# A change to a kernel

A Trainium2 kernel in Tile for eight cores. Each change is traced through the code before it is run; then its result is given, and at the end why.

## The inputs

From the reference program:

~~~python
kernel_name = 'mk_decoder_preln_d1_seqx_r2_f0b5b6'
~~~

The reference program's inputs, by name, type and shape, before any split over the cores:

~~~text
x: bfloat16 [2, 2048, 512]
ctx_1024: bfloat16 [2, 77, 512]
L0_attn_W_q: bfloat16 [512, 512]
L0_attn_W_k: bfloat16 [512, 512]
L0_attn_W_v: bfloat16 [512, 512]
L0_attn_W_o: bfloat16 [512, 512]
L0_ffn_weights: bfloat16 [512, 512]
L0_ffn_scale: bfloat16 [512]
L0_ffn_bias: bfloat16 [512]
~~~

## The kernel

This version passes the check below.

~~~python
import ml_dtypes
import numpy as np
import concourse.bass as bass
from concourse import mybir
B, S, D, H, DK, FC = 2, 2048, 512, 16, 32, 77
EPS = 1e-5
GELU_A = 0.044715
GELU_C = 1.5957691216057308
RC = 4.25
NPT = 18
NQ = 256
XCH = ((0, 0, 512), (1, 0, 512), (2, 0, 512), (3, 0, 256), (3, 256, 256))
OWNER = {0: (0, 0), 1: (0, 256), 2: (1, 0), 3: (1, 256), 4: (2, 0), 5: (2, 256), 6: (3, 0), 7: (4, 0)}
LAST = len(XCH) - 1
BLOCKS = [(0, (0, 1)), (1, (0, 1)), (0, (2,)), (1, (2,)), (0, (3,)), (1, (3,)), (2, (0, 1, 2, 3)), (3, (0, 1, 2, 3))]
BLOCKS += [(c, (4, 5)) for c in range(4)] + [(c, (6, 7)) for c in range(4)] + [(c, tuple(range(8))) for c in range(4, 8)]
def input_shard_spec():
    heads = (("core_b", "hbm"), None)
    return {
        "x": ("core_a", None, None),
        "ctx_1024": ("core_a", None, None),
        "L0_attn_W_q": heads,
        "L0_attn_W_k": heads,
        "L0_attn_W_v": heads,
    }
def _tables():
    inv = 1.0 / 10000.0 ** (np.arange(0, DK, 2, dtype=np.float32) / DK)
    ang = np.arange(S, dtype=np.float32)[None, :] * inv[:, None].astype(np.float32)
    cos = np.repeat(np.cos(ang), 2, axis=0)
    sin = np.repeat(np.sin(ang), 2, axis=0)
    sin[0::2] *= -1.0
    t = np.stack([np.tile(cos, (4, 1)), np.tile(sin, (4, 1))], axis=1)
    t = t.reshape(128, 2, 4, 512).transpose(2, 0, 1, 3)
    return np.ascontiguousarray(t).astype(np.float16)
class Clock:
    LAT = 0.2
    def __init__(self):
        self.t = {"pe": 0.0, "act": 0.0, "dve": 0.0, "pool": 0.0}
        self.mode = None
    def op(self, eng, cost, ready=0.0):
        start = max(self.t[eng], ready + self.LAT)
        self.t[eng] = start + cost
        return self.t[eng]
    def pe(self, cols, mode, ready=0.0):
        start = max(self.t["pe"] + (0.11 if mode != self.mode else 0.0), ready + self.LAT)
        self.mode = mode
        self.t["pe"] = start + cols / 1950.0
        return self.t["pe"]
def kernel(tc, ins, outs):
    nc = tc.nc
    bf, f32, f16, i32 = mybir.dt.bfloat16, mybir.dt.float32, mybir.dt.float16, mybir.dt.int32
    AF, ALU, ET = mybir.ActivationFunctionType, mybir.AluOpType, mybir.EngineType
    x, ctx = ins["x"], ins["ctx_1024"]
    out = outs[0]
    group = [list(range(8))]
    ck = Clock()
    rope_d = nc.inline_tensor(_tables(), name="rope_tables")
    cst = np.zeros((128, 256), np.float32)
    cst[:, :128] = np.eye(128)
    cst[np.arange(128), 128 + (np.arange(128) ^ 1)] = 1.0
    cst_d = nc.inline_tensor(cst.astype(ml_dtypes.bfloat16), name="const_mats")
    pid_pe = nc.tensor.partition_id()
    pid_sp = nc.sync.partition_id()
    slot0 = nc.tensor.snap((pid_pe // 4) * 4)
    tok0 = nc.sync.snap((pid_sp % 4) * 128)
    tok0s = nc.sync.snap((pid_sp % 4) * 64)
    with (
        tc.manual_schedule(engines={ET.PE, ET.Activation, ET.DVE, ET.Pool, ET.SP}),
        tc.sbuf_pool(name="const", bufs=1) as cp,
        tc.sbuf_pool(name="xin", bufs=2) as xp,
        tc.sbuf_pool(name="work", bufs=2) as wp,
        tc.sbuf_pool(name="once", bufs=1) as w1,
        tc.sbuf_pool(name="big", bufs=4) as bp,
        tc.sbuf_pool(name="od", bufs=4) as odp,
        tc.sbuf_pool(name="pt", bufs=NPT // 2) as pp,
        tc.psum_pool(name="ops", bufs=1) as ops,
        tc.psum_pool(name="mps", bufs=2) as mps,
    ):
        sps_pool = tc.psum_pool(name="sps", bufs=1)
        sps = sps_pool.__enter__()
        V_, A_, G_, T_ = nc.vector, nc.scalar, nc.gpsimd, nc.tensor
        xg = [bp.tile([128, 4, 512], bf, name="xg") for grp in range(4)]
        rope = [cp.tile([128, 2, 512], f16, name=f"rope{grp}") for grp in range(4)]
        cmat = cp.tile([128, 256], bf, name="cmat")
        ident, pswap = cmat[:, 0:128], cmat[:, 128:256]
        wraw = {nm: cp.tile([128, 512], bf, name=f"w{nm}") for nm in ("q", "k", "v")}
        A_.preload_act_table_set("natural_log_exp_and_others")
        def load_w(nm):
            nc.sync.dma_start(out=wraw[nm][:], in_=ins[f"L0_attn_W_{nm}"][:, :])
        for n in range(4):
            nc.sync.dma_start(out=xg[0][:, n, :], in_=x[0, n * 128 : (n + 1) * 128, :])
            if n == 0:
                nc.sync.dma_start(out=cmat[:], in_=cst_d[:, :])
        load_w("q")
        load_w("k")
        nc.sync.dma_start(out=rope[0][:], in_=rope_d[0])
        load_w("v")
        for grp in range(1, 4):
            nc.sync.dma_start(
                out=xg[grp][:],
                in_=x[0, grp * 512 : (grp + 1) * 512, :].rearrange("(n p) d -> p n d", p=128),
            )
            nc.sync.dma_start(out=rope[grp][:], in_=rope_d[grp])
        wo_raw = cp.tile([128, 4, 512], bf, name="wo_raw")
        nc.sync.dma_start(out=wo_raw[:], in_=ins["L0_attn_W_o"][:, :].rearrange("(n p) d -> p n d", p=128))
        wf_raw = cp.tile([128, 4, 512], bf, name="wf_raw")
        nc.sync.dma_start(out=wf_raw[:], in_=ins["L0_ffn_weights"][:, :].rearrange("(n p) d -> p n d", p=128))
        ctx_sb = cp.tile([FC, 512], bf, name="ctx_sb")
        nc.sync.dma_start(out=ctx_sb[:], in_=ctx[0, :, :])
        fscale = cp.tile([128, 4], bf, name="fscale")
        with nc.allow_non_contiguous_dma("small per-row scale"):
            nc.sync.dma_start(out=fscale[:], in_=ins["L0_ffn_scale"][:].rearrange("(n p) -> p n", p=128))
        biasb = cp.tile([128, 512], bf, name="biasb")
        nc.sync.dma_start(out=biasb[:], in_=ins["L0_ffn_bias"][:].unsqueeze(0).to_broadcast([128, 512]))
        xown = []
        for j, (grp, qo, nq) in enumerate(XCH):
            n = nq // 4
            t = cp.tile([n, 512], bf, name=f"xown{j}")
            off = tok0 if n == 128 else tok0s
            nc.sync.dma_start(out=t[:], in_=x[0, bass.ds(off + grp * 512 + qo, n), :])
            xown.append(t)
        dummy = cp.tile([128, 512], bf, name="dummy")
        V_.memset(dummy[:], 0.5)
        epsc = cp.tile([128, 1], f32, name="epsc")
        V_.memset(epsc[:], EPS)
        ones = cp.tile([128, 32], bf, name="ones")
        V_.memset(ones[:], 1.0)
        neghalf = cp.tile([128, 4], f32, name="neghalf")
        G_.memset(neghalf[:], -0.5)
        wtile = ops.tile([128, 2, NQ], f32, name="O")
        def warm(n):
            for _ in range(n):
                T_.matmul(wtile[:].rearrange("p a b -> p (a b)"), dummy[:, 0:128], dummy[:], start=True, stop=True)
        warm(8)
        xT = [cp.tile([128, 4, 512], bf, name=f"xT{grp}") for grp in range(4)]
        KT = [cp.tile([128, 512], bf, name=f"K{g}") for g in range(4)]
        QT = [cp.tile([128, 512], bf, name=f"Q{g}") for g in range(4)]
        V = [cp.tile([128, 4, 128], bf, name=f"V{grp}") for grp in range(4)]
        mv = [cp.tile([128, 4, 2], f32, name=f"mv{grp}") for grp in range(4)]
        nb = [cp.tile([128, 4], f32, name=f"nb{grp}") for grp in range(4)]
        rs = [cp.tile([128, 4], f32, name=f"rs{grp}") for grp in range(4)]
        def stats(grp, lo, hi):
            st = wp.tile([128, 2, 6], f32, name="st")
            for n in range(lo, hi):
                V_.bn_stats(st[:, n - lo, :], xg[grp][:, n, :])
            for n in range(lo, hi):
                V_.bn_aggr(mv[grp][:, n, :], st[:, n - lo, :])
        wT = {}
        def score_tile(three):
            return sps.tile([128, 3, 512], f32, name="s3") if three else sps.tile([128, 2, 512], f32, name="s2")
        def wtrans(nm):
            ps = score_tile(nm == "q")
            v = ps[:, 0:2, :].rearrange("p a b -> p (a b)").rearrange("p (d n) -> p d n", n=256)
            for dt in range(4):
                T_.matmul(v[:, dt, :], wraw[nm][:, dt * 128 : (dt + 1) * 128], cmat[:], start=True, stop=True)
            wT[nm] = cp.tile([128, 4, 256], bf, name=f"wT{nm}")
            return v, wT[nm]
        def ln_exp(grp, lo, hi):
            lv = wp.tile([128, 4], f32, name="lv")
            A_.activation(lv[:, lo:hi], mv[grp][:, lo:hi, 1], AF.Ln, bias=epsc[:, 0:1])
            A_.activation(rs[grp][:, lo:hi], lv[:, lo:hi], AF.Exp, scale=-0.5)
        xh = {}
        st23 = cp.tile([128, 2, 6], f32, name="st23")
        def normalise_x(eng, grp, n):
            t = wp.tile([128, 512], bf, name=f"xh{n % 2}")
            if eng is V_:
                V_.tensor_scalar(t[:], xg[grp][:, n, :], mv[grp][:, n, 0:1], rs[grp][:, n : n + 1], ALU.subtract, ALU.mult)
            else:
                G_.tensor_scalar(t[:], xg[grp][:, n, :], rs[grp][:, n : n + 1], nb[grp][:, n : n + 1], ALU.mult, ALU.add)
            xh[grp, n] = t
        def neg_mean_rstd(grp, lo, hi):
            G_.tensor_tensor(out=nb[grp][:, lo:hi], in0=mv[grp][:, lo:hi, 0], in1=rs[grp][:, lo:hi], op=ALU.mult)
            G_.tensor_scalar(nb[grp][:, lo:hi], nb[grp][:, lo:hi], -1.0, 0.0, ALU.mult, ALU.add)
        def group_rstd(grp, lo, hi):
            ve = wp.tile([128, 4], f32, name="ve")
            G_.tensor_scalar(ve[:, lo:hi], mv[grp][:, lo:hi, 1], 1.0, EPS, ALU.mult, ALU.add)
            G_.tensor_tensor(out=rs[grp][:, lo:hi], in0=ve[:, lo:hi], in1=neghalf[:, lo:hi], op=ALU.pow)
            neg_mean_rstd(grp, lo, hi)
        def rope_add(grp, t, dst, sl):
            r = wp.tile([128, 2, 256], bf, name="tt")
            V_.tensor_tensor(out=r[:], in0=t, in1=rope[grp][:, :, sl], op=ALU.mult)
            V_.tensor_tensor(out=dst[:, sl], in0=r[:, 0, :], in1=r[:, 1, :], op=ALU.add)
        def project(nm, t, grp, sl):
            for half in range(2):
                for dt in range(4):
                    T_.matmul(t[:, half, :], wT[nm][:, dt, half * 128 : half * 128 + 128], xT[grp][:, dt, sl], start=dt == 0, stop=dt == 3)
        def bank(t, i):
            return t[:, i, :].rearrange("p (a b) -> p a b", a=2)
        ha, hb = slice(0, 256), slice(256, 512)
        stats(0, 0, 2)
        ln_exp(0, 0, 2)
        psq, tq = wtrans("q")
        V_.bn_stats(st23[:, 0, :], xg[0][:, 2, :])
        normalise_x(V_, 0, 0)
        normalise_x(V_, 0, 1)
        A_.activation(tq[:], psq, AF.Copy)
        x01 = mps.tile([128, 2, 4, 128], bf, name="m")
        for n in range(2):
            for dt in range(4):
                T_.transpose(x01[:, n, dt, :], xh[0, n][:, dt * 128 : (dt + 1) * 128], ident)
        psk, tk = wtrans("k")
        A_.activation(tk[:], psk, AF.Copy)
        warm(3)
        V_.bn_stats(st23[:, 1, :], xg[0][:, 3, :])
        for n in range(2):
            V_.bn_aggr(mv[0][:, 2 + n, :], st23[:, n, :])
        group_rstd(0, 2, 4)
        for n in range(2):
            V_.tensor_copy(xT[0][:, :, n * 128 : (n + 1) * 128], x01[:, n, :, :])
        t2 = score_tile(True)
        t3 = score_tile(False)
        project("q", bank(t2, 0), 0, ha)
        normalise_x(V_, 0, 2)
        normalise_x(V_, 0, 3)
        rope_add(0, bank(t2, 0), QT[0], ha)
        project("k", bank(t3, 0), 0, ha)
        x23 = mps.tile([128, 2, 4, 128], bf, name="m")
        for n in range(2):
            for dt in range(4):
                T_.transpose(x23[:, n, dt, :], xh[0, 2 + n][:, dt * 128 : (dt + 1) * 128], ident)
        A_.activation(xT[0][:, :, 256:512].rearrange("p d (n t) -> p n d t", n=2), x23[:], AF.Copy)
        rope_add(0, bank(t3, 0), KT[0], ha)
        stats(1, 0, 2)
        group_rstd(1, 0, 2)
        ck.t.update(pe=0.0, act=0.0, dve=1.5, pool=1.5)
        k_ready = [0.0] + [1e9] * 7
        q_ready = [0.0] + [1e9] * 7
        v_ready = [1e9] * 8
        s_ready = [0.0, 0.0, 2.5] + [1e9] * 5
        psum = {"free": 0.0, "last": 0.0}
        def released(e):
            psum["free"], psum["last"] = psum["last"], e
            return e
        def evac(cost, e):
            return released(ck.op("dve", cost, e))
        def rotary_q(grp):
            p1 = mps.tile([128, 512], f32, name="m")
            for dt in range(4):
                if dt == 2:
                    yield 0.0, 1024, "hold"
                T_.matmul(p1[:], wT["q"][:, dt, 0:128], xT[grp][:, dt, :], start=dt == 0, stop=dt == 3)
                e = ck.pe(512, "f")
            ps = wp.tile([128, 512], bf, name="p1s")
            V_.tensor_copy(ps[:], p1[:])
            e = evac(0.65, e)
            t1 = wp.tile([128, 512], bf, name="t1")
            V_.tensor_tensor(out=t1[:], in0=ps[:], in1=rope[grp][:, 0, :], op=ALU.mult)
            ck.op("dve", 0.4)
            yield e, 512
            p2 = mps.tile([128, 512], f32, name="m")
            T_.matmul(p2[:], pswap, ps[:], start=True, stop=True)
            e = ck.pe(512, "f", e)
            t2 = wp.tile([128, 512], bf, name="t2")
            V_.tensor_tensor(out=t2[:], in0=p2[:], in1=rope[grp][:, 1, :], op=ALU.mult)
            e = evac(0.65, e)
            V_.tensor_tensor(out=QT[grp][:], in0=t1[:], in1=t2[:], op=ALU.add)
            e = ck.op("dve", 0.45)
            q_ready[2 * grp] = q_ready[2 * grp + 1] = e
        def v_half(hg):
            grp, o = hg // 2, 2 * (hg % 2)
            yield 0.0, 512
            ps = mps.tile([128, 2, 128], f32, name="m")
            for n in range(2):
                if n:
                    yield 0.0, 512, "hold"
                for dt in range(4):
                    T_.matmul(ps[:, n, :], xT[grp][:, dt, (o + n) * 128 : (o + n + 1) * 128], wT["v"][:, dt, :], start=dt == 0, stop=dt == 3)
                e = ck.pe(512, "f")
            V_.tensor_copy(V[grp][:, o : o + 2, :], ps[:])
            v_ready[hg] = evac(0.4, e)
        def rstd_of(hg):
            grp, o = hg // 2, 2 * (hg % 2)
            stats(grp, o, o + 2)
            group_rstd(grp, o, o + 2)
            s_ready[hg] = ck.op("pool", 1.3, ck.op("dve", 1.4))
        def normalised(hg, eng):
            grp, o = hg // 2, 2 * (hg % 2)
            for n in range(o, o + 2):
                normalise_x(eng, grp, n)
                e = ck.op("dve", 0.35, s_ready[hg]) if eng is V_ else ck.op("pool", 0.75, s_ready[hg])
            return e
        def turned(hg, e):
            grp, o = hg // 2, 2 * (hg % 2)
            yield e, 512
            ps = mps.tile([128, 4, 256], bf, name="m")
            for n in range(2):
                if n:
                    yield e, 512, "hold"
                for dt in range(4):
                    T_.transpose(ps[:, dt, n * 128 : (n + 1) * 128], xh[grp, o + n][:, dt * 128 : (dt + 1) * 128], ident)
                e2 = ck.pe(512, "f", e)
            V_.tensor_copy(xT[grp][:, :, o * 128 : o * 128 + 256], ps[:])
            x_ready[hg] = evac(0.65, e2)
        def rotated(nm, hg, pool):
            grp, o = hg // 2, 2 * (hg % 2)
            sl = slice(o * 128, o * 128 + 256)
            dst = KT[grp] if nm == "k" else QT[grp]
            if pool is mps:
                yield x_ready[hg], 1024
            else:
                yield x_ready[hg], 1024, "hold"
            pk = pool.tile([128, 2, 256], f32, name="m" if pool is mps else "O")
            for half in range(2):
                if half:
                    yield 0.0, 1024, "hold"
                for dt in range(4):
                    T_.matmul(pk[:, half, :], wT[nm][:, dt, half * 128 : half * 128 + 128], xT[grp][:, dt, sl], start=dt == 0, stop=dt == 3)
                e = ck.pe(1024, "f", x_ready[hg])
            rope_add(grp, pk[:], dst, sl)
            e = ck.op("dve", 0.65, e)
            if pool is mps:
                released(e)
            (k_ready if nm == "k" else q_ready)[hg] = ck.op("dve", 0.3)
        def keys(hg):
            yield from rotated("k", hg, mps)
        x_ready = [0.0] * 8
        def first_task():
            yield 0.3, 1024
            pk = mps.tile([128, 2, 256], f32, name="m")
            project("k", pk, 0, hb)
            e = ck.pe(2048, "f")
            rope_add(0, pk[:], KT[0], hb)
            evac(0.65, e)
            k_ready[1] = ck.op("dve", 0.3, e)
            e2 = normalised(2, G_)
            yield 0.3, 1024, "hold"
            pq = ops.tile([128, 2, NQ], f32, name="O")
            project("q", pq, 0, hb)
            e = ck.pe(2048, "f")
            rope_add(0, pq[:], QT[0], hb)
            q_ready[1] = ck.op("dve", 0.95, e)
            rstd_of(3)
            yield from turned(2, e2)
            n3 = normalised(3, G_)
            yield from rotated("k", 2, ops)
            yield from turned(3, n3)
            yield from rotated("k", 3, ops)
            rstd_of(4)
            yield from rotated("q", 2, mps)
            n4 = normalised(4, G_)
            yield from rotated("q", 3, ops)
            yield 0.0, 512
            ps = mps.tile([128, 4, 128], bf, name="m")
            for dt in range(4):
                T_.transpose(ps[:, dt, :], wraw["v"][:, dt * 128 : (dt + 1) * 128], ident)
            wT["v"] = cp.tile([128, 4, 128], bf, name="wTv")
            V_.tensor_copy(wT["v"][:], ps[:])
            e = evac(0.4, ck.pe(512, "f"))
            rstd_of(5)
            yield e, 0
            yield from v_half(0)
            yield from v_half(1)
            yield from turned(4, n4)
            n5 = normalised(5, G_)
            yield from v_half(2)
            yield from keys(4)
            rstd_of(6)
            yield from v_half(3)
            yield from turned(5, n5)
            n6 = normalised(6, G_)
            yield from v_half(4)
            yield from keys(5)
            rstd_of(7)
            yield from turned(6, n6)
            n7 = normalised(7, G_)
            yield from v_half(5)
            yield from keys(6)
            yield from turned(7, n7)
            yield from v_half(6)
            yield from keys(7)
            yield from v_half(7)
        def q_task(grp):
            yield 0.0, 1024
            yield from rotary_q(grp)
        late = {}
        def evac_t(dst, src, cols):
            V_.tensor_copy(dst, src)
            return evac(0.065 + cols * 0.52 / 1000, ck.t["pe"])
        def wo_task():
            woT = bp.tile([128, 4, 512], bf, name="xg")
            for g in range(4):
                yield 0.0, 512
                ps = mps.tile([128, 4, 128], bf, name="m")
                for m in range(4):
                    T_.transpose(ps[:, m, :], wo_raw[:, m, g * 128 : (g + 1) * 128], ident)
                ck.pe(512, "f")
                evac_t(woT[:, g, :], ps[:].rearrange("p a b -> p (a b)"), 512)
            late["woT"] = woT
        def wf_task():
            sg = bp.tile([128, 4, 512], bf, name="xg")
            sm = cp.tile([128, 4], f32, name="sgm")
            sst = cp.tile([128, 4, 6], f32, name="sst")
            smv = cp.tile([128, 4, 2], f32, name="smv")
            fs = cp.tile([128, 4], f32, name="fs32")
            V_.tensor_copy(fs[:], fscale[:])
            for n in range(4):
                G_.tensor_scalar(sg[:, n, :], wf_raw[:, n, :], 0.0, 2.0, ALU.is_ge, ALU.mult)
                e = ck.op("pool", 2.1)
                yield e, 0
            for n in range(4):
                V_.bn_stats(sst[:, n, :], sg[:, n, :])
                ck.op("dve", 0.65)
                yield ck.t["dve"], 0
            for n in range(4):
                V_.bn_aggr(smv[:, n, :], sst[:, n, :])
            V_.tensor_copy(sm[:], smv[:, :, 0])
            for n in range(4):
                V_.tensor_scalar(sg[:, n, :], sg[:, n, :], sm[:, n : n + 1], fs[:, n : n + 1], ALU.subtract, ALU.mult)
                e = ck.op("dve", 0.33)
                if n % 2:
                    yield ck.t["dve"], 0
            wfT = bp.tile([128, 4, 512], bf, name="xg")
            for dt in range(4):
                yield e, 512
                ps = mps.tile([128, 4, 128], bf, name="m")
                for n in range(4):
                    T_.transpose(ps[:, n, :], sg[:, n, dt * 128 : (dt + 1) * 128], ident)
                ck.pe(512, "f")
                evac_t(wfT[:, dt, :], ps[:].rearrange("p a b -> p (a b)"), 512)
            late["wfT"] = wfT
        def ctx_task():
            cm = cp.tile([FC, 1], f32, name="cm")
            cc = w1.tile([FC, 512], bf, name="cc")
            V_.tensor_reduce(out=cm[:], in_=ctx_sb[:], axis=mybir.AxisListType.X, op=ALU.add)
            V_.tensor_scalar(cm[:], cm[:], 1.0 / 512.0, None, ALU.mult)
            V_.tensor_scalar(cc[:], ctx_sb[:], cm[:, 0:1], None, ALU.subtract)
            yield ck.op("dve", 1.2), 512
            cT = cp.tile([128, 4, FC], bf, name="cT")
            ps = mps.tile([128, 4, 128], bf, name="m")
            for dt in range(4):
                T_.transpose(ps[:, dt, 0:FC], cc[:, dt * 128 : (dt + 1) * 128], ident[0:FC, 0:FC])
            ck.pe(512, "f")
            evac_t(cT[:], ps[:, :, 0:FC], 4 * FC)
            late["cT"] = cT
        fin = {}
        def tmp(shape, dt, final, name):
            return (fin["pool"] if final else mps).tile(shape, dt, name=name if final else "m")
        def row_rstd(src, n):
            st = wp.tile([128, 6], f32, name="lst")
            V_.bn_stats(st[:n], src)
            m = wp.tile([128, 2], f32, name="lmv")
            V_.bn_aggr(m[:n], st[:n])
            e = ck.op("dve", 0.75)
            r = wp.tile([128, 1], f32, name="lrs")
            ve = wp.tile([128, 1], f32, name="lve")
            G_.tensor_scalar(ve[:n], m[:n, 1:2], 1.0, EPS, ALU.mult, ALU.add)
            G_.tensor_tensor(out=r[:n], in0=ve[:n], in1=neghalf[:n, 0:1], op=ALU.pow)
            return r, ck.op("pool", 0.9, e)
        def transposed(src, n, final):
            ps = tmp([128, 4, 128], bf, final, "fxt")
            for dt in range(4):
                T_.transpose(ps[:, dt, :n], src[:n, dt * 128 : (dt + 1) * 128], ident[:n, :n])
            e = ck.pe(512, "f")
            xt = wp.tile([128, 4, 128], bf, name="lxt")
            if final:
                A_.activation(xt[:, :, :n], ps[:, :, :n], AF.Copy)
            else:
                V_.tensor_copy(xt[:, :, :n], ps[:, :, :n])
                e = evac(0.4, e)
            return xt, e
        def tail(j, rcv, ready, final):
            grp, qo, nq = XCH[j]
            n = nq // 4
            if not final:
                yield ready, 1024
            wo = tmp([128, 512], f32, final, "fwo")
            if final:
                T_.matmul(wo[:n], ident[:n, :n], xown[j][:], start=True, stop=False)
                warm_tail(2)
            for g in range(4):
                if g == 2 and not final:
                    yield 0.0, 1024, "hold"
                T_.matmul(wo[:n], rcv[:, bass.ds(slot0 + g, 1), :], late["woT"][:, g, :], start=g == 0 and not final, stop=g == 3)
                e = ck.pe(512, "f", ready)
            x1 = wp.tile([128, 512], bf, name="x1")
            if final:
                A_.activation(x1[:n], wo[:n], AF.Copy)
                r, er = row_rstd(wo[:n], n)
                warm_tail(2)
            else:
                V_.tensor_tensor(out=x1[:n], in0=wo[:n], in1=xown[j][:], op=ALU.add)
                e = evac(0.65, e)
                r, er = row_rstd(x1[:n], n)
            yield e, 512
            xt, e = transposed(x1, n, final)
            if final:
                warm_tail(1)
            yield e, 400
            hp = tmp([128, FC], f32, final, "fsm")
            for dt in range(4):
                T_.matmul(hp[:n], xt[:, dt, :n], late["cT"][:, dt, :], start=dt == 0, stop=dt == 3)
            e = ck.pe(400, "f", e)
            g = wp.tile([128, FC], bf, name="g")
            if final or fin.get("gelu"):
                A_.activation(g[:n], hp[:n], AF.Gelu_apprx_tanh, scale=r[:n, 0:1])
                e = max(e, er) + 0.5
                released(e)
            else:
                h = wp.tile([128, FC], f32, name="h")
                V_.tensor_scalar(h[:n], hp[:n], r[:n, 0:1], None, ALU.mult)
                evac(0.15, max(e, er))
                u = wp.tile([128, FC], f32, name="u")
                V_.tensor_tensor(out=u[:n], in0=h[:n], in1=h[:n], op=ALU.mult)
                V_.scalar_tensor_tensor(out=u[:n], in0=u[:n], scalar=1.0 / GELU_A, in1=h[:n], op0=ALU.add, op1=ALU.mult)
                e = ck.op("dve", 0.5)
                while ck.t["act"] < e and not state.get("drain"):
                    yield max(e - 2.5, ck.t["pe"] + 0.15), 0
                A_.activation(u[:n], u[:n], AF.Exp, scale=-GELU_C * GELU_A)
                e = ck.op("act", 0.15, e)
                V_.tensor_scalar(u[:n], u[:n], 1.0, None, ALU.add)
                V_.reciprocal(u[:n], u[:n])
                V_.tensor_tensor(out=g[:n], in0=u[:n], in1=h[:n], op=ALU.mult)
                e = ck.op("dve", 1.0, e)
            if final:
                op = tmp([128, 512], f32, final, "fop")
                T_.matmul(op[:n], ident[:n, :n], x1[:n], start=True, stop=False)
                warm_tail(3)
            yield e, 128
            gp = tmp([128, 128], bf, final, "fsm")
            T_.transpose(gp[:FC, :n], g[:n], ident[:n, :n])
            gT = wp.tile([128, 128], bf, name="gT")
            V_.tensor_copy(gT[:FC, :n], gp[:FC, :n])
            e = evac(0.15, ck.pe(128, "f", e))
            yield e, 512
            if not final:
                op = tmp([128, 512], f32, final, "fop")
            T_.matmul(op[:n], gT[:FC, :n], ctx_sb[:], start=not final, stop=True)
            e = ck.pe(512, "f", e)
            x2 = wp.tile([128, 512], bf, name="x2")
            if final:
                A_.activation(x2[:n], op[:n], AF.Copy)
                r, er = row_rstd(op[:n], n)
                warm_tail(2)
            else:
                V_.tensor_tensor(out=x2[:n], in0=op[:n], in1=x1[:n], op=ALU.add)
                e = evac(0.65, e)
                r, er = row_rstd(x2[:n], n)
            yield e, 512
            xt, e = transposed(x2, n, final)
            if final:
                warm_tail(1)
            yield e, 1024
            yp = tmp([128, 512], f32, final, "fwo")
            for dt in range(4):
                if dt == 2:
                    yield 0.0, 1024, "hold"
                T_.matmul(yp[:n], xt[:, dt, :n], late["wfT"][:, dt, :], start=dt == 0, stop=dt == 3)
                e = ck.pe(512, "f", e)
            y = wp.tile([128, 512], bf, name="y")
            V_.scalar_tensor_tensor(out=y[:n], in0=yp[:n], scalar=r[:n, 0:1], in1=biasb[:n], op0=ALU.mult, op1=ALU.add)
            evac(0.65, max(e, er))
            V_.tensor_scalar(y[:n], y[:n], 100.0, -100.0, ALU.min, ALU.max)
            yo = xp.tile([n, 512], bf, name=f"yo{n}")
            V_.tensor_tensor(out=yo[:], in0=x2[:n], in1=y[:n], op=ALU.add)
            ck.op("dve", 0.6)
            ev = (xp if n == 64 else w1).tile([n, 8, 512], bf, name=f"ev{n}")
            with tc.collective(replica_groups=group, shared_outs=[ev[:]], sems=1) as cc:
                cc.remote_dma_broadcast_einops(ev[:], yo[:], remote_sem=cc.sems[0], repeat="R p f -> S p R f")
                cc.wait_inc(cc.sems[0], 16, acquire=[ev[:]])
            t0 = grp * 512 + qo
            for b in range(2):
                nc.sync.dma_start(out=out[b, t0 : t0 + nq, :].rearrange("(r p) f -> p r f", p=n), in_=ev[:, 4 * b : 4 * b + 4, :])
        def warm_tail(k):
            if "warm" not in fin:
                fin["warm"] = fin["pool"].tile([128, 512], f32, name="fwarm")
            for _ in range(k):
                T_.matmul(fin["warm"][:], dummy[:, 0:128], dummy[:], start=True, stop=True)
        def pool_reciprocal(o, e):
            z = odp.tile([128, NQ], f32, name="rz")
            t = w1.tile([128, NQ], f32, name="rt")
            V_.tensor_scalar(z[:].bitcast(i32), o.bitcast(i32), 0x7FFFFFFF, None, ALU.bitwise_xor)
            e = ck.op("dve", 0.33, e)
            mul = lambda a, b, c: G_.tensor_tensor(out=a, in0=b, in1=c, op=ALU.mult)
            mul(t[:], o, z[:])
            G_.tensor_scalar(t[:], t[:], 1.0, -2.0 * RC, ALU.mult, ALU.add)
            mul(z[:], z[:], t[:])
            mul(t[:], o, z[:])
            G_.tensor_scalar(t[:], t[:], 1.0, 2.0 * RC * RC, ALU.mult, ALU.add)
            mul(z[:], z[:], t[:])
            return z, ck.op("pool", 3.5, e)
        snd = {}
        def normalise(c, o, e):
            X, off = OWNER[c]
            n = XCH[X][2] // 4
            if X not in snd:
                snd[X] = xp.tile([128, 8, n], bf, name=f"snd{n}")
            dst = [snd[X][:, lo + off // n : lo + (off + NQ) // n, :].rearrange("p a b -> p (a b)") for lo in (0, 4)]
            if c < 5:
                w, e = pool_reciprocal(o[:, 1, :], e)
                G_.tensor_tensor(out=w[:], in0=o[:, 0, :], in1=w[:], op=ALU.mult)
                for d in dst:
                    G_.tensor_scalar(d, w[:], -1.0 / RC**4, 0.0, ALU.mult, ALU.add)
                e = ck.op("pool", 1.5, e)
            else:
                r = w1.tile([128, NQ], f32, name="rcp")
                if X < LAST:
                    V_.reciprocal(r[:], o[:, 1, :])
                    e = ck.op("dve", 1.7, e)
                else:
                    lr = w1.tile([128, NQ], f32, name="lr")
                    A_.activation(lr[:], o[:, 1, :], AF.Ln)
                    A_.activation(r[:], lr[:], AF.Exp, scale=-1.0)
                    A_.preload_act_table_set("gelu_apprx_tanh_and_others")
                    fin["gelu"] = True
                V_.tensor_tensor(out=dst[0], in0=o[:, 0, :], in1=r[:], op=ALU.mult)
                V_.tensor_copy(dst[1], dst[0])
                e = ck.op("dve", 0.55, e)
            return e
        def exchange(X, e):
            n = XCH[X][2] // 4
            rcv = xp.tile([128, 8, n], bf, name=f"rcv{n}")
            with tc.collective(replica_groups=group, shared_outs=[rcv[:]], sems=1) as cc:
                cc.remote_dma_broadcast_einops(rcv[:], snd[X][:], remote_sem=cc.sems[0], rearrange="R p S f -> S p R f")
                cc.wait_inc(cc.sems[0], 16, acquire=[rcv[:]])
            tasks.append(tail(X, rcv, e + 2.5, X == LAST))
        tasks = [first_task(), q_task(2), wo_task(), ctx_task(), wf_task(), q_task(3)]
        Ptile, exp_end = {}, {}
        avq = []
        state = {"O": None, "o_free": 0.0, "width": 1}
        od, begun = {}, set()
        left = {X: sum(len(k) for c, k in BLOCKS if OWNER[c][0] == X) for X in range(len(XCH))}
        parts = {c: sum(1 for d, _ in BLOCKS if d == c) for c, _ in BLOCKS}
        active = []
        def heads():
            while len(active) < state["width"] and tasks:
                advance([tasks.pop(0), None], new=True)
            held = [a for a in active if len(a[1]) > 2]
            return held or active
        def advance(a, new=False):
            try:
                a[1] = next(a[0])
                if new:
                    active.append(a)
            except StopIteration:
                if not new:
                    active.remove(a)
        def ready_at(a):
            w = a[1]
            return w[0] if len(w) > 2 or w[1] == 0 else max(w[0], psum["free"])
        def av_ready(c, kp, first, last):
            e = max(exp_end[c, kp], v_ready[kp])
            return max(e, state["o_free"]) if first else e
        def emit_av():
            c, kp, first, last = avq.pop(0)
            e = av_ready(c, kp, first, last)
            X, off = OWNER[c]
            if first:
                state["O"] = ops.tile([128, 2, NQ], f32, name="O")
            O = state["O"]
            kg = kp // 2
            for which in range(2):
                for f in range(2):
                    kn = 2 * (kp % 2) + f
                    for h in range(4):
                        lhsT = V[kg][:, kn, 32 * h : 32 * h + 32] if which == 0 else ones[:]
                        T_.matmul(
                            O[32 * h : 32 * h + 32, which, :], lhsT, Ptile[c, kp, h][:, f, :],
                            start=first and f == 0 and which == 0, stop=last and f == 1, tile_position=(0, 32 * h), skip_group_check=True,
                        )
                    e2 = ck.pe(NQ, "c", e)
            if not last:
                left[X] -= 1
                return
            left[X] -= 1
            if X == LAST:
                exchange(X, normalise(c, O, e2))
                return
            if c not in od:
                od[c] = odp.tile([128, 2, NQ], f32, name="od")
            if c in begun:
                V_.tensor_tensor(out=od[c][:], in0=O[:], in1=od[c][:], op=ALU.add)
            else:
                V_.tensor_copy(od[c][:], O[:])
            begun.add(c)
            state["o_free"] = e2 = ck.op("dve", 0.65, e2)
            parts[c] -= 1
            if parts[c] == 0:
                e2 = normalise(c, od[c], e2)
            if left[X] == 0:
                exchange(X, e2)
        def fill(limit):
            kind = None
            while True:
                now = ck.t["pe"]
                if now >= limit:
                    return
                hs = heads()
                slack = SLACK
                fit = [a for a in hs if ready_at(a) + ck.LAT <= now + 0.05 and now + a[1][1] / 1950.0 + 0.1 <= limit + slack]
                av_ok = avq and av_ready(*avq[0]) + ck.LAT <= now + 0.05 and now + 0.64 <= limit + slack
                if kind == "av" and len(avq) <= AVMAX + 2:
                    fit = [a for a in fit if a[1][1] == 0 or len(a[1]) > 2]
                if kind == "f" and len(avq) <= AVMAX + 2:
                    av_ok = False
                if av_ok and len(avq) > AVMAX:
                    emit_av()
                    kind = "av"
                elif fit:
                    kind = "f" if fit[0][1][1] else kind
                    advance(fit[0])
                elif av_ok:
                    kind = "av"
                    emit_av()
                else:
                    nxt = [ready_at(a) for a in hs] + ([av_ready(*avq[0])] if avq else [])
                    nxt = [v for v in nxt if now < v + ck.LAT < limit]
                    if not nxt:
                        return
                    ck.t["pe"] = min(nxt) + ck.LAT
        SLACK, AVMAX = 0.6, 5
        hist = []
        units = []
        for c, kps in BLOCKS:
            for kp in kps:
                for h in range(4):
                    units.append((c, kp, h, kp == kps[0], kp == kps[-1]))
        u1, nbatch = 0, 0
        while u1 < len(units):
            u0, size = u1, 2 if nbatch % 2 else 3
            u1, nbatch = u0 + size, nbatch + 1
            state["width"] = 2 if u0 >= 100 else 1
            batch = units[u0:u1]
            while True:
                need = max(max(k_ready[kp], q_ready[c]) for c, kp, _, _, _ in batch)
                now = ck.t["pe"]
                if need <= now + 0.3:
                    break
                hs = heads()
                if hs and ready_at(hs[0]) <= now + 0.05 and (need > 1e8 or now + hs[0][1][1] / 1950.0 <= need + 0.3):
                    advance(hs[0])
                elif avq and av_ready(*avq[0]) <= now and now + 0.65 <= need:
                    emit_av()
                else:
                    ck.t["pe"] = min([need] + [ready_at(a) for a in hs[:1] if ready_at(a) > now + 0.05])
            nb_ = len(batch)
            s = score_tile(size == 3)
            sv = s[:].rearrange("p b (f n) -> p b f n", f=2)
            for f in range(2):
                for i, (c, kp, h, _, _) in enumerate(batch):
                    kn, qo = 2 * (kp % 2) + f, NQ * (c % 2)
                    T_.matmul(
                        sv[:, i, f, :], KT[kp // 2][32 * h : 32 * h + 32, kn * 128 : (kn + 1) * 128], QT[c // 2][32 * h : 32 * h + 32, qo : qo + NQ],
                        start=True, stop=True, tile_position=(32 * h, 0),
                    )
            e = ck.pe(2 * NQ, "r", hist[-2] if len(hist) > 1 else 0.0)
            pt = pp.tile([128, size, 2, NQ], bf, name=f"pt_{size}")
            A_.activation(pt[:, :nb_], sv[:, :nb_], AF.Exp, scale=DK ** -0.5)
            e = ck.op("act", 0.051 + 0.4267 * nb_, e)
            hist.append(e)
            for i, (c, kp, h, first, last) in enumerate(batch):
                Ptile[c, kp, h] = pt[:, i]
                if h == 3:
                    exp_end[c, kp] = e
                    avq.append((c, kp, first, last))
            while len(avq) > (NPT * 5) // 8 - 3:
                if v_ready[avq[0][1]] > 1e8:
                    advance(heads()[0])
                else:
                    emit_av()
            if u1 >= len(units):
                break
            fill(hist[-2] + ck.LAT if len(hist) > 1 else ck.t["pe"])
        state["drain"] = True
        sps_pool.__exit__(None, None, None)
        fin_pool = tc.psum_pool(name="fps", bufs=1)
        fin["pool"] = fin_pool.__enter__()
        while avq:
            fit = [a for a in heads() if len(a[1]) > 2 or ready_at(a) <= ck.t["pe"]]
            if fit and av_ready(*avq[0]) > ck.t["pe"]:
                advance(fit[0])
            else:
                emit_av()
        while heads():
            advance(min(heads(), key=ready_at))
        fin_pool.__exit__(None, None, None)
~~~

## The check

Each version is built for the chip and then run in the instruction-level simulator with its race detector on. The run must end, and the outputs must be finite and agree with the reference within bounds. A version can fail by a data race, a semaphore race, a deadlock, NaN or inf, wrong values, a read of memory that it has not written, or a refusal by the build. The simulator fills memory that was never written with NaN and refuses most reads of bytes that still belong to an earlier tile. Tile gives a tile its slot at its first write; tiles of one tag take their slots in the order in which the code first writes them, while other ready work may be reordered; a deadlock over slots is found when the kernel is built.

## Change 1, to the kernel above

~~~diff
--- before.py
+++ after.py
@@ -466,7 +466,6 @@
             wo = tmp([128, 512], f32, final, "fwo")
             if final:
                 T_.matmul(wo[:n], ident[:n, :n], xown[j][:], start=True, stop=False)
-                warm_tail(2)
             for g in range(4):
                 if g == 2 and not final:
                     yield 0.0, 1024, "hold"
@@ -476,15 +475,12 @@
             if final:
                 A_.activation(x1[:n], wo[:n], AF.Copy)
                 r, er = row_rstd(wo[:n], n)
-                warm_tail(2)
             else:
                 V_.tensor_tensor(out=x1[:n], in0=wo[:n], in1=xown[j][:], op=ALU.add)
                 e = evac(0.65, e)
                 r, er = row_rstd(x1[:n], n)
             yield e, 512
             xt, e = transposed(x1, n, final)
-            if final:
-                warm_tail(1)
             yield e, 400
             hp = tmp([128, FC], f32, final, "fsm")
             for dt in range(4):
@@ -514,7 +510,6 @@
             if final:
                 op = tmp([128, 512], f32, final, "fop")
                 T_.matmul(op[:n], ident[:n, :n], x1[:n], start=True, stop=False)
-                warm_tail(3)
             yield e, 128
             gp = tmp([128, 128], bf, final, "fsm")
             T_.transpose(gp[:FC, :n], g[:n], ident[:n, :n])
@@ -530,15 +525,12 @@
             if final:
                 A_.activation(x2[:n], op[:n], AF.Copy)
                 r, er = row_rstd(op[:n], n)
-                warm_tail(2)
             else:
                 V_.tensor_tensor(out=x2[:n], in0=op[:n], in1=x1[:n], op=ALU.add)
                 e = evac(0.65, e)
                 r, er = row_rstd(x2[:n], n)
             yield e, 512
             xt, e = transposed(x2, n, final)
-            if final:
-                warm_tail(1)
             yield e, 1024
             yp = tmp([128, 512], f32, final, "fwo")
             for dt in range(4):
@@ -760,16 +752,19 @@
             if u1 >= len(units):
                 break
             fill(hist[-2] + ck.LAT if len(hist) > 1 else ck.t["pe"])
-        state["drain"] = True
+        state["drain"], state["width"] = True, 3
         sps_pool.__exit__(None, None, None)
         fin_pool = tc.psum_pool(name="fps", bufs=1)
         fin["pool"] = fin_pool.__enter__()
-        while avq:
-            fit = [a for a in heads() if len(a[1]) > 2 or ready_at(a) <= ck.t["pe"]]
-            if fit and av_ready(*avq[0]) > ck.t["pe"]:
-                advance(fit[0])
-            else:
+        while avq or heads():
+            now = ck.t["pe"]
+            hs = heads()
+            nxt = min(hs, key=ready_at) if hs else None
+            if avq and (not hs or av_ready(*avq[0]) <= max(now, ready_at(nxt))) and not (hs and len(nxt[1]) > 2):
                 emit_av()
-        while heads():
-            advance(min(heads(), key=ready_at))
+            elif len(nxt[1]) > 2 or ready_at(nxt) <= now + 0.6:
+                advance(nxt)
+            else:
+                warm_tail(1)
+                ck.t["pe"] += 0.27
         fin_pool.__exit__(None, None, None)
~~~

### Trace

1. The diff, in its order.
 - Five deletions drop `warm_tail(2)`, `(2)`, `(1)`, `(3)`, `(2)` and `(1)` from the final path of `tail`. These touch only tag "fwarm" and the PE queue.
 - `state["drain"], state["width"] = True, 3` raises the number of active generators from 2 to 3. This touches the slots of `wp` (two per tag), `mps` tag "m" (two), `xp` (two).
 - The two drain loops become one loop, which picks between `emit_av`, `advance(nxt)` and `warm_tail(1)` with `ck.t["pe"] += 0.27`. This touches the order of emission, tag "fwarm" and the model clock.

2. The removed matmuls. Each wrote `fin["warm"][:]` with `start=True, stop=True`, and nothing reads that tile. No wait hung on them. `wo` is opened by `T_.matmul(wo[:n], ident..., start=True, stop=False)` and closed by `stop=g == 3`; that group was not using the warm bank. The values do not change.

3. The PSUM space. Before the drain: `ops` 2*256*4 = 2048 bytes, one bank; `mps` two; `sps` three for "s3" and two for "s2"; eight in all. After `sps_pool.__exit__`, `fps` has fwo, fxt, fsm, fop and fwarm at one bank each, so five. The sum is again eight, and no tag is added.

4. The new first call of `warm_tail`. Can it come before its tile or its pool exists? `fin["pool"]` is set above the loop, and `warm_tail` makes the tile when "warm" is missing. It may now be the first user of a bank that a score tile held. The remaining readers there are `A_.activation(pt[:, :nb_], sv[:, :nb_], AF.Exp, ...)`, all already emitted and dependent only on earlier PE work. PE can wait for them without a cycle. The operands `dummy` were filled by `V_.memset(dummy[:], 0.5)` at the start.

5. Bank sharing with open groups. The final tail opens `op` in "fop" with `stop=False` and then yields; its second matmul has `start=not final`, so False. Between them may come warm matmuls (fwarm), the transpose to "fsm", or a tail's "m" tiles. The Trainium skill's PSUM page says that a first matmul clears written-bits over its own 2 KiB bank only. All of these are other banks, so the identity contribution of x1 survives.

6. Does the new loop always move on?
 - With `hs` empty, `avq` is non-empty, the first test holds by `not hs`, and `nxt` is not touched.
 - With `avq` empty, `nxt` exists.
 - With both present and AV later, `advance` or a warm step follows.
 - Each warm step adds 0.27 to `ck.t["pe"]`, so a finite `ready_at(nxt)` is reached. Example: ready 5.0 at now 2.0 gives nine steps to 4.43, then 5.0 <= 5.03 and it advances.
 - The tail's own `while ck.t["act"] < e and not state.get("drain")` ends, since drain is True.
 - `v_ready` and `exp_end` are finite by then, because all score batches are emitted.

7. The hold protocol. Can an "m" tile stay half written while others take slots? `heads` returns only generators with a three-element yield when there is one. The loop then refuses AV by `not (hs and len(nxt[1]) > 2)` and advances it by `len(nxt[1]) > 2`. In the tail the plain yields come after the reader of each `mps` tile: `hp` is read by `V_.tensor_scalar(h[:n], hp[:n], ...)` before the exp yield. So three active generators still have at most one open "m" tile.

8. The width of three against `wp` with two slots. A non-final tail holds `x1` from its first segment until `V_.tensor_tensor(out=x2[:n], in0=op[:n], in1=x1[:n], ...)`. Three tails all between those points would make the third `x1` wait for a read issued later, which could be a slot deadlock. "lrs", "lxt" and "g" are alike. So the question is which tails can be active together.

9. The order of tails. The pairs number 64: c0 to c3 end at pair 32, c4 at 40, c5 at 48, c6 at 56, c7 at 64. Tails 0 and 1 come near pairs 28 and 32, tail 2 at 48, tail 3 at 56, and tail 4 at 64. Before the drain `while len(avq) > (NPT * 5) // 8 - 3` leaves at most 90 // 8 - 3 = 8 entries, so c6 is fully emitted and tail 3 has been appended. Only tail 4 can be added in the drain.

10. Is tail 2 still alive then? In the model a batch costs 0.051 + 0.4267 per unit, about 0.447 per unit, so a query block of 32 units takes about 14.3. Take T as the end of c5's exponentials. Its last AV falls within a few units of time; copy 0.65, reciprocal 1.7 and products 0.55 follow, plus the 2.5 of `e + 2.5`: ready near T + 7. A tail costs roughly 8 to 10 in chained steps, so it ends near T + 17. The drain begins near T + 28.6. There is a margin of about ten.

11. Tails 0 and 1 are appended about 28 units of time before c6 begins and are further ahead. The earlier tasks are forced sooner: `q_ready` for c6 needs `q_task(3)`, the last task in front of the tails. So at the drain the active set is tail 3, and later tail 4: two, as with width 2. This is an estimate, and a much slower tail 2 would break it.

12. Two tails on two slots. Tail 3 takes one `x1`, tail 4 the other. "lrs" of a tail's second `row_rstd` comes after its first `r` was read by `h` or Gelu, so each tail has one live. "lxt" is read by the matmuls before the second `transposed`. "rcv64", "snd64", "yo64" and "ev64" have two slots in `xp` for exactly tails 3 and 4. No third claimant.

13. The first segment of the final tail has no leading yield, so `heads()` emits it at once after `exchange`. PE and ACT then wait for `rcv`. Its arrival depends on sends of `snd` that come from `normalise(7, ...)`, emitted earlier on every core. Tail 3's later collective does not stand before it unless emitted before it, and then it is so on all cores, because the clock is the same build-time model. No cycle.

14. Activation tables. Tail 3 may emit `AF.Exp` or `AF.Gelu_apprx_tanh` before or after `fin["gelu"] = True`. If Exp follows the Gelu preload, the Trainium skill's ScalarE page says the compiler back end puts a load before each activation that needs one. Both formulas compute the tanh Gelu to the same degree, so values stay within reach of the check.

15. Weighing. Nothing certain is found. The riskiest new access is a third live `x1` in two `wp` slots under width 3; it is closed by step 10's estimate, with exchanges 32 units apart and only tail 3 left when the final tail starts. The forecast is that the version passes, with deadlock as the residual risk.

Verdict before the run: it passes the check (chance of passing: 83 in 100).

### Result

The version deadlocked.

~~~text
concourse.bass_interp.DeadlockException: Deadlock detected!
Tile x1_2988 (needed by I-2989, InstActivation from kernel.py::476) is waiting for a slot of tag 'x1' (without tag= or offset=, a tile's tag is its name) of pool 'work' (bufs=2); all of that tag's slots are held by x1_2627, x1_2943.
If the tiles on a line above must be live at the same time, raise bufs= for their tag or give some of them another tag.
Core 0, ins I-2991, InstBNStats from kernel.py::440 deadlocked waiting for instruction I-2989, InstActivation from kernel.py::476 to complete in instruction I-2991
Core 0, ins I-2993, InstBNStatsAggregate from kernel.py::442 deadlocked waiting for instruction I-2991, InstBNStats from kernel.py::440 to complete in instruction I-2993
Core 0, ins I-2996, InstTensorScalarPtr from kernel.py::446 deadlocked waiting for instruction I-2993, InstBNStatsAggregate from kernel.py::442 to complete in instruction I-2996
Core 0, ins I-2997, InstTensorTensor from kernel.py::447 deadlocked waiting for instruction I-2996, InstTensorScalarPtr from kernel.py::446 to complete in instruction I-2997
Core 0, ins I-3001, InstTensorCopy from kernel.py::517 deadlocked waiting for instruction I-2993, InstBNStatsAggregate from kernel.py::442 to start in instruction I-3001
Core 0, ins I-3008, InstTensorCopy from kernel.py::458 deadlocked waiting for instruction I-3001, InstTensorCopy from kernel.py::517 to start in instruction I-3008
Core 0, ins I-3010, InstMatmult from kernel.py::522 deadlocked waiting for instruction I-3001, InstTensorCopy from kernel.py::517 to complete in instruction I-3010
Core 0, ins I-3012, InstTensorTensor from kernel.py::529 deadlocked waiting for instruction I-3010, InstMatmult from kernel.py::522 to complete in instruction I-3012
Core 0, ins I-3012, InstTensorTensor from kernel.py::529 deadlocked waiting for instruction I-3008, InstTensorCopy from kernel.py::458 to start in instruction I-3012
Core 0, ins I-3014, InstBNStats from kernels/tile_own_bdd
~~~

## Trying a fix

Line 476 is the final tail's `A_.activation(x1[:n], wo[:n], AF.Copy)`. It needs a third `x1`, while x1_2627 and x1_2943 hold both slots of pool 'work'. Only tail 4 is final, so the holders are non-final tails, likely 2 and 3. I-2991 reads behind I-2989. I-3001 (`gT`), I-3008 (`lxt`) and I-3012 (`x2`, line 529, a last read of one `x1`) follow on DVE, so that release stands behind the write that waits for it. The message is cut after I-3014. `state["width"] = ..., 3` let `heads` start the final tail beside two unfinished ones; steps 10 and 11 excluded that by estimated times. A repair can bound live tails by the slots, or raise `bufs=` for their tags or give some of the tiles another tag. `x2`, `g`, `lxt` and `lrs` also have two, so restoring width 2 covers all; a private `x1` tag would not.

~~~diff
--- before.py
+++ after.py
@@ -753,5 +753,5 @@
                 break
             fill(hist[-2] + ck.LAT if len(hist) > 1 else ck.t["pe"])
-        state["drain"], state["width"] = True, 3
+        state["drain"], state["width"] = True, 2
         sps_pool.__exit__(None, None, None)
         fin_pool = tc.psum_pool(name="fps", bufs=1)
~~~

With width 2 the final tail starts only after one earlier generator has ended, so a third `x1` is written after its slot's last reader in program order. The same bound covers the other 'work' tags, and no tile or byte is added. The merged loop with its warm matmuls stays. The remaining risk is its new interleaving of AVs and tails, which the first deadlock may have hidden; PSUM stays at eight banks and held generators still go first. Chance of passing: 91 in 100.

The patched version passed the check.

The run confirms that width 2 removes the slot cycle and that the merged drain loop passes with it; the patched version was not run on a chip. The patch cures the fault by bounding the live tails. It gives up the third active generator, and so the overlap of the final tail with two unfinished ones. It does not prove the try's reading that the holders are tails 2 and 3, nor that `x2`, `g`, `lxt` or `lrs` would have blocked.

## Why change 1 failed

The rule is that a tag whose tile is held across a yield needs as many slots as there can be generators holding one. With fewer slots, a write that waits for a slot must not need a read that itself stands behind that write, by queue order or through a chain of waits.

Before the change `state["width"]` was at most 2, equal to `bufs=2` of `work`, whatever the clock model said. That equality protected the `x1` tiles. No program exists after such a build, so nothing reaches a chip.

The trace in hindsight. Step 10 went wrong. It closed the danger step 8 had stated correctly with "so it ends near T + 17" and "a margin of about ten". The "8 to 10 in chained steps" for a tail was never added up from the code, and a tail was treated as running as soon as it is ready. But during the batches a tail advances mostly where `fill` finds it in `fit`, behind earlier active tasks and, when `avq` is long, often behind AVs; the non-final path may also yield repeatedly at `while ck.t["act"] < e and not state.get("drain")`. The step's "within a few units of time" for c5's last AV is unsupported too: `avq` may keep eight pairs of about 1.8 each, some 14 units, which is more than the margin. Step 11's "two, as with width 2", step 12's "Tail 3 takes one `x1`, tail 4 the other" (its "No third claimant" holds only for the `xp` tags) and step 15's "only tail 3 left when the final tail starts" rest on that guess and are false for the failing version; in the patched version the bound of two is kept by the width itself.

Step 13 noted the immediate first segment of the final tail, yet did not join it to step 8, and its "No cycle" considered only the exchange. Step 1's "Five deletions" is a miscount without consequence: six `warm_tail` calls are removed.

To carry over. When a change raises how many generators may be active, compare the new bound with `bufs` of every tag a generator holds across a yield, and do not replace that bound by an estimate of when earlier ones finish.
